# Message stage: three of four row additions moved to VectorE, the accumulator copy moved to ScalarE, and the tables and semaphores that feed them

A Trainium2 kernel in raw Bass, reviewed for correctness before it was run.

## The reference

~~~python
import numpy as np
import jax
import jax.numpy as jnp
def _softmax(x, axis=-1):
    return jax.nn.softmax(x, axis=axis)
def _gelu(x):
    return jax.nn.gelu(x, approximate=True)
def _silu(x):
    return jax.nn.silu(x)
def _sigmoid(x):
    return jax.nn.sigmoid(x)
def _layernorm(x, axis=-1, eps=1e-05):
    m = jnp.mean(x, axis=axis, keepdims=True)
    v = jnp.var(x, axis=axis, keepdims=True)
    return (x - m) / jnp.sqrt(v + eps)
def _scatter_add(tgt, idx, src, axis=0):
    return tgt.at[idx].add(src)
def _segment_sum(src, seg, n):
    return jax.ops.segment_sum(src, seg, n)
kernel_name = 'mk_gnn_resnorm_d2_gnn_r32_0ab05b'
def setup_inputs(seed: int=0):
    np.random.seed(seed)
    _w = jnp.asarray
    def _rec_inputs():
        import jax
        import jax.numpy as jnp
        _gk = jax.random.key(seed)
        x = -0.000202 + 1 * jax.random.normal(jax.random.fold_in(_gk, 1), (50000, 128), jnp.float32)
        src = jax.random.randint(jax.random.fold_in(_gk, 2), (50000,), 0, 50000, jnp.int32)
        dst = jnp.minimum((50000 * jax.random.uniform(jax.random.fold_in(_gk, 3), (50000,)) ** 2.0).astype(jnp.int32), 49999)
        _o = jnp.argsort(dst, stable=True)
        src = src[_o]
        dst = dst[_o]
        return (x, src, dst)
    x, src, dst = _rec_inputs()
    def _L0_gnn_setup():
        import jax, jax.numpy as jnp
        import numpy as np
        N_NODES = 50000
        N_EDGES = 18750
        D_IN = 128
        D_OUT = 128
        BN_EPS = 1e-05
        key = jax.random.key(seed)
        ks = jax.random.split(key, 6)
        X = jax.random.normal(ks[0], (N_NODES, D_IN), dtype=jnp.float32)
        W = jax.random.normal(ks[1], (D_IN, D_OUT), dtype=jnp.float32) * (1.0 / np.sqrt(D_IN))
        Wres = jax.random.normal(ks[2], (D_IN, D_OUT), dtype=jnp.float32) * (1.0 / np.sqrt(D_IN))
        gamma = jnp.ones((D_OUT,), dtype=jnp.float32)
        beta = jnp.zeros((D_OUT,), dtype=jnp.float32)
        src = jax.random.randint(ks[3], (N_EDGES,), 0, N_NODES, dtype=jnp.int32)
        dst = jax.random.randint(ks[4], (N_EDGES,), 0, N_NODES, dtype=jnp.int32)
        return {'X': X, 'W': W, 'Wres': Wres, 'gamma': gamma, 'beta': beta, 'src': src, 'dst': dst}
    _L0_gnn_all = _L0_gnn_setup()
    _L0_gnn_in = {k: v for k, v in _L0_gnn_all.items() if k in ('W', 'Wres', 'gamma', 'beta')}
    del _L0_gnn_all
    def _L1_gnn_setup():
        import jax, jax.numpy as jnp
        import numpy as np
        N = 50000
        E = 25000
        D = 128
        L = 2
        EPS = 1e-05
        def _layer_norm(y, g, b):
            mu = jnp.mean(y, axis=-1, keepdims=True)
            var = jnp.mean((y - mu) ** 2, axis=-1, keepdims=True)
            return (y - mu) * jax.lax.rsqrt(var + EPS) * g + b
        key = jax.random.key(seed)
        ks = jax.random.split(key, 16)
        x = jax.random.normal(ks[0], (N, D), dtype=jnp.float32)
        edge_index = jax.random.randint(ks[1], (2, E), 0, N, dtype=jnp.int64)
        s = 1.0 / np.sqrt(D)
        s2 = 1.0 / np.sqrt(2 * D)
        return {'x': x, 'edge_index': edge_index, 'W_enc': jax.random.normal(ks[2], (D, D), jnp.float32) * s, 'b_enc': jnp.zeros((D,), jnp.float32), 'msg_W1': jax.random.normal(ks[3], (L, D, 2 * D), jnp.float32) * s2, 'msg_b1': jnp.zeros((L, D), jnp.float32), 'msg_W2': jax.random.normal(ks[4], (L, D, D), jnp.float32) * s, 'msg_b2': jnp.zeros((L, D), jnp.float32), 'upd_W': jax.random.normal(ks[5], (L, D, 2 * D), jnp.float32) * s2, 'upd_b': jnp.zeros((L, D), jnp.float32), 'ln_g': jnp.ones((L, D), jnp.float32), 'ln_b': jnp.zeros((L, D), jnp.float32), 'W_out': jax.random.normal(ks[6], (D, D), jnp.float32) * s, 'b_out': jnp.zeros((D,), jnp.float32)}
    _L1_gnn_all = _L1_gnn_setup()
    _L1_gnn_in = {k: v for k, v in _L1_gnn_all.items() if k in ('W_enc', 'b_enc', 'msg_W1', 'msg_b1', 'msg_W2', 'msg_b2', 'upd_W', 'upd_b', 'ln_g', 'ln_b', 'W_out', 'b_out')}
    del _L1_gnn_all
    return {'x': x, 'src': src, 'dst': dst, 'L0_gnn_W': _L0_gnn_in['W'], 'L0_gnn_Wres': _L0_gnn_in['Wres'], 'L0_gnn_gamma': _L0_gnn_in['gamma'], 'L0_gnn_beta': _L0_gnn_in['beta'], 'L1_gnn_W_enc': _L1_gnn_in['W_enc'], 'L1_gnn_b_enc': _L1_gnn_in['b_enc'], 'L1_gnn_msg_W1': _L1_gnn_in['msg_W1'], 'L1_gnn_msg_b1': _L1_gnn_in['msg_b1'], 'L1_gnn_msg_W2': _L1_gnn_in['msg_W2'], 'L1_gnn_msg_b2': _L1_gnn_in['msg_b2'], 'L1_gnn_upd_W': _L1_gnn_in['upd_W'], 'L1_gnn_upd_b': _L1_gnn_in['upd_b'], 'L1_gnn_ln_g': _L1_gnn_in['ln_g'], 'L1_gnn_ln_b': _L1_gnn_in['ln_b'], 'L1_gnn_W_out': _L1_gnn_in['W_out'], 'L1_gnn_b_out': _L1_gnn_in['b_out']}
def reference(x, src, dst, L0_gnn_W, L0_gnn_Wres, L0_gnn_gamma, L0_gnn_beta, L1_gnn_W_enc, L1_gnn_b_enc, L1_gnn_msg_W1, L1_gnn_msg_b1, L1_gnn_msg_W2, L1_gnn_msg_b2, L1_gnn_upd_W, L1_gnn_upd_b, L1_gnn_ln_g, L1_gnn_ln_b, L1_gnn_W_out, L1_gnn_b_out):
    import jax
    import jax.numpy as jnp
    def _L0_gnn_ref(X, W, Wres, gamma, beta, src, dst):
        import jax, jax.numpy as jnp
        import numpy as np
        N_NODES = 50000
        N_EDGES = 18750
        D_IN = 128
        D_OUT = 128
        BN_EPS = 1e-05
        N = X.shape[0]
        ones_e = jnp.ones(src.shape[0], dtype=X.dtype)
        deg_out = jnp.clip(jax.ops.segment_sum(ones_e, src, num_segments=N), 1.0)
        deg_in = jnp.clip(jax.ops.segment_sum(ones_e, dst, num_segments=N), 1.0)
        norm_src = jax.lax.rsqrt(deg_out)[:, None]
        norm_dst = jax.lax.rsqrt(deg_in)[:, None]
        h = X * norm_src
        agg = jax.ops.segment_sum(h[src], dst, num_segments=N)
        agg = agg * norm_dst
        gX = jax.nn.relu(agg @ W)
        gX = gX + jax.nn.relu(X @ Wres)
        mean = jnp.mean(gX, axis=0)
        var = jnp.mean(jnp.square(gX - mean), axis=0)
        out = gamma * (gX - mean) * jax.lax.rsqrt(var + BN_EPS) + beta
        return out
    def _L1_gnn_ref(x, edge_index, W_enc, b_enc, msg_W1, msg_b1, msg_W2, msg_b2, upd_W, upd_b, ln_g, ln_b, W_out, b_out):
        import jax, jax.numpy as jnp
        import numpy as np
        N = 50000
        E = 25000
        D = 128
        L = 2
        EPS = 1e-05
        def _layer_norm(y, g, b):
            mu = jnp.mean(y, axis=-1, keepdims=True)
            var = jnp.mean((y - mu) ** 2, axis=-1, keepdims=True)
            return (y - mu) * jax.lax.rsqrt(var + EPS) * g + b
        h = x @ W_enc.T + b_enc
        row, col = (edge_index[0], edge_index[1])
        n_layers = msg_W1.shape[0]
        for l in range(n_layers):
            m = jnp.concatenate([h[row], h[col]], axis=-1)
            m = jax.nn.relu(m @ msg_W1[l].T + msg_b1[l])
            m = m @ msg_W2[l].T + msg_b2[l]
            agg = jax.ops.segment_sum(m, col, num_segments=h.shape[0])
            upd = jnp.concatenate([h, agg], axis=-1) @ upd_W[l].T + upd_b[l]
            h = _layer_norm(h + upd, ln_g[l], ln_b[l])
        return h @ W_out.T + b_out
    edge_index = jnp.stack([src, dst])
    x = _layernorm(x + _L0_gnn_ref(x, L0_gnn_W, L0_gnn_Wres, L0_gnn_gamma, L0_gnn_beta, src, dst), axis=-1)
    x = _layernorm(x + _L1_gnn_ref(x, edge_index, L1_gnn_W_enc, L1_gnn_b_enc, L1_gnn_msg_W1, L1_gnn_msg_b1, L1_gnn_msg_W2, L1_gnn_msg_b2, L1_gnn_upd_W, L1_gnn_upd_b, L1_gnn_ln_g, L1_gnn_ln_b, L1_gnn_W_out, L1_gnn_b_out), axis=-1)
    return x
_drawn_inputs = setup_inputs
def setup_inputs(seed=0):
    import zlib
    import numpy as np
    out = dict(_drawn_inputs(seed))
    spreads = {'L0_gnn_gamma': (1.0, 0.2),
     'L0_gnn_beta': (0.0, 0.1),
     'L1_gnn_b_enc': (0.0, 0.1),
     'L1_gnn_msg_b1': (0.0, 0.1),
     'L1_gnn_msg_b2': (0.0, 0.1),
     'L1_gnn_upd_b': (0.0, 0.1),
     'L1_gnn_ln_g': (1.0, 0.2),
     'L1_gnn_ln_b': (0.0, 0.1),
     'L1_gnn_b_out': (0.0, 0.1)}
    factors = {}
    for name, (base, spread) in spreads.items():
        noise = np.random.default_rng([zlib.crc32(name.encode()), seed]).standard_normal(out[name].shape)
        drawn = base * np.exp(spread * noise) if base else spread * noise
        out[name] = jnp.asarray(drawn.astype(out[name].dtype))
    for name, factor in factors.items():
        out[name] = (out[name] * factor).astype(out[name].dtype)
    return out
~~~

## The kernel before

This version passed the check below.

Parts that the change does not touch are left out, as marked.

~~~python
from contextlib import ExitStack
import concourse.bass as bass
from concourse import mybir
F32, F16, I32 = mybir.dt.float32, mybir.dt.float16, mybir.dt.int32
ALU, ACT, AX = mybir.AluOpType, mybir.ActivationFunctionType, mybir.AxisListType
P = 128
N, E, D, L = 50000, 50000, 128, 2
J = 4
CH = P * J
NC = -(-N // CH)
NPAD = NC * CH
LAST = (N - (NC - 1) * CH) // J
COLS = NC * J
TP = 392
EFULL = E // TP
EREST = E - EFULL * TP
ESPLIT = EFULL // 16 * 16
SG = 8
SNG = TP // SG
HI, HP, LO = 25, 32, 16
QT = TP // 4
NCHUNK = TP // J
S = 2 * TP
NB = S // 4
RE = 64
RC = 8
RG = 4
HR, QR, BEHIND = 3, 3, 2
ADDED, SPARE = 2, 3
XR = 4
HELD = 0
RING = 4
DB, DR = 4, 3
SHARE = 4
PRE = 48
W = P + J
EW = -(-NCHUNK // 3)
EPS = 1e-5
class Mem:
    def semaphore(self, nc, name):
        self.sems.append(nc.alloc_semaphore(self.tag + name))
# ... lines 42 to 61 left out
def parts(c):
    return LAST if is_last(c) else P
def loaded(nc, engine, at, most=2 ** 31 - 1):
    return nc.values_load_multi_w_load_instructions(
        at, engines=(engine,), min_val=0, max_val=most, skip_runtime_bounds_check_because="the table is made in range")[1]
# ... lines 67 to 72 left out
def rank_stage(nc, m, a):
    with ExitStack() as ctx:
        sem = lambda n: m.semaphore(nc, n)
        sb = lambda n, s, d=F32: ctx.enter_context(nc.sbuf_tensor(m.tag + n, s, d))
        pb = lambda n, k: ctx.enter_context(nc.psum_tensor(m.tag + n, [P, k, 512], F32))
# ... lines 78 to 102 left out
        with nc.Block() as block:
# ... lines 104 to 129 left out
            def _(dve):
# ... lines 131 to 199 left out
                nc.vector.tensor_tensor(wide[0:HI, :, :], cnt[0:HI, :].unsqueeze(1).to_broadcast([HI, HI, LO]),
                                        m.ident[0:HI, 0:HI].unsqueeze(2).to_broadcast([HI, HI, LO]), ALU.mult).then_inc(s_wide, 1)
                link(nc.vector.tensor_tensor_scan(out=run[:], data0=cnt[:], data1=m.zero_h[:, 0:1].to_broadcast([P, LO]), initial=over[:],
                                                  op0=ALU.add, op1=ALU.add))
# ... lines 204 to 218 left out
                def pick(b):
# ... lines 220 to 222 left out
                    nc.vector.tensor_tensor(picked[:, b % 2, :, :], ps_r[:, b % 2, 0:P].rearrange("p (u l) -> p u l", l=LO),
                                            hot_lo[:, b * SG:b * SG + SG, :], ALU.mult).then_inc(s_pick, 1)
                    dve.wait_ge(s_pick, b + 1)
                    nc.vector.tensor_reduce(m.pos[:, b * SG:b * SG + SG], picked[:, b % 2, :, :], AX.X, ALU.add).then_inc(s_pos, 1)
# ... lines 227 to 335 left out
def place_stage(nc, m, x):
    R = 4
    with ExitStack() as ctx:
        sem = lambda n: m.semaphore(nc, n)
        sb = lambda n, s, d=F32: ctx.enter_context(nc.sbuf_tensor(m.tag + n, s, d))
        pb = lambda n: ctx.enter_context(nc.psum_tensor(m.tag + n, [P, 512], F32))
# ... lines 342 to 349 left out
        with nc.Block() as block:
# ... lines 351 to 366 left out
            def _(dve):
# ... lines 368 to 372 left out
                def scale(c):
# ... lines 374 to 378 left out
                    nc.vector.tensor_tensor(rows(h), rows(xin), m.norm[0:k, 0, c * J:(c + 1) * J].unsqueeze(2).to_broadcast([k, J, D]),
                                            ALU.mult).then_inc(s_h, 1)
                for g in range(SNG):
                    if g >= 2:
# ... lines 383 to 445 left out
def plan_stage(nc, m):
    K = TP // 4
    with ExitStack() as ctx:
        sem = lambda n: m.semaphore(nc, n)
        sb = lambda n, s, d=F32: ctx.enter_context(nc.sbuf_tensor(m.tag + n, s, d))
        pb = lambda n, k: ctx.enter_context(nc.psum_tensor(m.tag + n, [P, k, 512], F32))
# ... lines 452 to 479 left out
        with nc.Block() as block:
            @block.gpsimd
            def _(pool):
# ... lines 483 to 492 left out
                for e in range(PRE):
                    nc.gpsimd.indirect_dma_start(
                        out=m.ring[:, e * W:e * W + P], out_offset=None, in_=m.table_h[:, :],
                        in_offset=bass.IndirectOffsetOnAxis(ap=m.esrc[:, e:e + 1], axis=0)).then_inc(s_row, 16)
                pool.wait_ge(s_row, 16 * PRE)
            @block.vector
            def _(dve):
# ... lines 500 to 556 left out
                link(nc.vector.tensor_tensor(sen_row[:, 1:1 + TP], sen_row[:, 1:1 + TP], row_n[:, 1:1 + TP], ALU.add))
                dve.sem_inc(s_rows, 1)
                link(nc.vector.tensor_copy(ended_in[:, 3:3 + TP], sen_row[0:1, 1:1 + TP]))
                link(nc.vector.tensor_scalar(ended_in[:, 3:3 + TP], ended_in[:, 3:3 + TP], 2, None, ALU.arith_shift_right))
                for k in range(3):
                    nc.vector.tensor_tensor(same[:, k, :], ended_in[:, k:k + TP], ended_in[:, 3:3 + TP], ALU.is_equal)
                link(nc.vector.tensor_scalar(m.where[:], ended_in[:, 3:3 + TP], 2, None, ALU.arith_shift_left))
                for k in range(3):
                    link(nc.vector.tensor_tensor(m.where[:], m.where[:], same[:, k, :], ALU.add))
                link(nc.vector.tensor_scalar(ends[:, 4, 0:NCHUNK], ended_in[:, 3:3 + TP].rearrange("o (c j) -> o c j", j=4)[:, :, 3], 1.0, 2.0, ALU.add, ALU.mult))
                dve.wait_ge(s_cols, 1)
                for k in range(4):
                    for q in range(3):
                        nc.vector.tensor_copy(cols[:, k, q:q + 1], ps_c[0:K, q, k * P:k * P + 1])
                    nc.vector.tensor_copy(cnt_w[:, k, :], ps_c[0:K, 2, k * P:(k + 1) * P])
                    link(nc.vector.tensor_copy(cols[:, k, 3:4], ps_s[0][0:K, 0, k * P:k * P + 1]))
                    nc.vector.tensor_scalar(ended[:, k, :], step[0:K, :], cols[:, k, 0:1], None, ALU.is_gt)
                    nc.vector.tensor_scalar(ended1[:, k, :], step[0:K, :], cols[:, k, 1:2], None, ALU.is_gt)
                    nc.vector.tensor_scalar(full[:, k, :], bound[:], cols[:, k, 3:4], None, ALU.is_gt)
# ... lines 576 to 611 left out
                table = m.steps[:].rearrange("o (b k) -> o b k", k=2)
                def pack(to, bits, fields, first):
                    link(nc.vector.tensor_copy(to, fields[0]))
                    for k, field in enumerate(fields[1:]):
# ... lines 616 to 620 left out
                link(nc.vector.tensor_scalar(reach, reach, 1, None, ALU.add))
                pack(table[:, :, 1], 5, [reach] + [of(3, j) for j in range(4)], 7)
                for j in range(1, J):
                    done = nc.vector.scalar_tensor_tensor(out=far[:, j - 1, :], in0=of(1, 0), scalar=-1.0, in1=of(1, j), op0=ALU.mult, op1=ALU.add)
                link(done)
                link(nc.vector.tensor_copy(m.wins[:, 0:NB], far[:, 0, :]))
                for j in range(2, J):
                    link(nc.vector.scalar_tensor_tensor(out=m.wins[:, 0:NB], in0=far[:, j - 1, :], scalar=2 * j - 2, in1=m.wins[:, 0:NB],
                                                        op0=ALU.logical_shift_left, op1=ALU.bitwise_or))
                spots, added = (t[:].rearrange("o (b k) -> o b k", k=2) for t in (m.spots, m.added))
                nc.vector.tensor_scalar(spots[:, 0:NB, 1], of(3, 0), float(P), None, ALU.mult)
                link(nc.vector.tensor_tensor(far[:, 2, :], far[:, 2, :], of(3, 0), ALU.add))
                nc.vector.tensor_scalar(spots[:, 1:NB, 0], far[:, 2, 0:NB - 1], float(P), None, ALU.mult)
                for j in range(ADDED):
                    done = nc.vector.tensor_scalar(added[:, 0:NB, j], of(2, j), float(W), None, ALU.mult)
                link(done)
                nc.vector.tensor_copy(m.slots[:, 0:NB], table[:, :, 1])
                link(nc.vector.tensor_scalar(tf[:, 2, :], sen_row[0:1, 1:1 + TP].rearrange("o (c j) -> o c j", j=4)[:, :, 3], 1.0, None, ALU.add))
                link(nc.vector.tensor_copy(ends[:, 0, 0:NCHUNK], tf[:, 2, :]))
# ... lines 640 to 649 left out
            def _(pe):
# ... lines 651 to 690 left out
                R = S // 7
# ... lines 692 to 696 left out
            def _(act):
                R = S // 7
                act.wait_ge(s_flat, 1)
                nc.scalar.copy(flat[:, 0:4, :].rearrange("r k e -> r (k e)"), ps_s[1][0:R, 0, :]).then_inc(s_flat_t, 1)
                nc.scalar.copy(flat[:, 4:7, :].rearrange("r k e -> r (k e)"), ps_s[1][0:R, 1, 0:3 * P]).then_inc(s_flat_t, 1)
                act.wait_ge(s_flat_t, 2)
                act.dma_start(m.table_d.rearrange("o (k r e) -> r (o k) e", k=7, r=R), flat[:]).then_inc(s_d, 16)
                act.wait_ge(s_d, 16)
def edge_stage(nc, m, table, agg, x):
    F, AR, first = P + 1, 3, PRE // 4
    where = lambda j: (j // 2) * 512 + (j % 2) * W
    with ExitStack() as ctx:
        sem = lambda n: m.semaphore(nc, n)
        sb = lambda n, s, d=F32: ctx.enter_context(nc.sbuf_tensor(m.tag + n, s, d))
        pb = lambda n, k, b=2: ctx.enter_context(nc.psum_tensor(m.tag + n, [P, b, k], F32))
# ... lines 712 to 726 left out
        with nc.Block() as block:
            @block.sync
            def _(sp):
# ... lines 730 to 733 left out
                for c in range(NCHUNK):
                    if c % 24 == 0:
                        ends = load(mybir.EngineType.SP, m.chunk_end[0:1, c // 3:c // 3 + 8])
                    at, to = c % RC, turn_back(c)
                    sp.wait_ge(s_chain, third(ends, c) if c < NCHUNK - 1 else S)
                    sp.dma_start(agg[to * P:(to + 1) * P, :], acc[:, at * J * W:(at + 1) * J * W]).then_inc(s_out[c % 2], 16)
                    sp.dma_start(m.deg[:, 1, to * J:(to + 1) * J], acc[:, at * J * W:(at + 1) * J * W].rearrange("p (j w) -> p j w", w=W)[:, :, D],
                                 allow_slow_non_contiguous=True).then_inc(s_out[c % 2], 16)
# ... lines 742 to 745 left out
            def _(pool):
                pool.sem_inc(s_prow, first)
                def landed(g):
                    pool.wait_ge(s_row[g % RG], 64 * (g // RG + 1 - first // RG))
                    pool.sem_inc(s_prow, 1)
                for g in range(first, NCHUNK):
                    if g >= RE // 4:
                        k = g - RE // 4
                        if k % 24 == 0:
                            ends = load(mybir.EngineType.Pool, m.tile_end[0:1, k // 3:k // 3 + 8])
                        pool.wait_ge(s_seg, third(ends, k))
                        pool.sem_inc(s_go, 1)
                    for j in range(4):
                        e = 4 * g + j
                        nc.gpsimd.indirect_dma_start(
                            out=ring[:, e % RE * W:e % RE * W + P], out_offset=None, in_=table[:, :],
                            in_offset=bass.IndirectOffsetOnAxis(ap=m.esrc[:, e:e + 1], axis=0)).then_inc(s_row[g % RG], 16)
                    if g >= first + RG - 2:
                        landed(g - (RG - 2))
# ... lines 765 to 767 left out
            def _(dve):
                nc.vector.memset(acc[:], 0.0).then_inc(s_zero, 1)
                dve.wait_ge(s_zero, 1)
                slots = {}
# ... lines 772 to 776 left out
                def chain(i):
# ... lines 778 to 783 left out
                    for j in range(4):
# ... lines 785 to 788 left out
                        nc.vector.scalar_tensor_tensor(out=to, in0=to, scalar=m.keep[:, s:s + 1], in1=ps_a[:, i % AR, where(j):where(j) + F],
                                                       op0=ALU.mult, op1=ALU.add).then_inc(s_chain, 1)
                def relu_x(c):
                    dve.wait_ge(s_res, c + 1)
# ... lines 793 to 797 left out
                for i in range(NB + lag + 2):
# ... lines 799 to 802 left out
                    if i >= 5 and i % 2 == 1:
                        relu_x((i - 5) // 2)
                dve.wait_ge(s_n, RC + NCHUNK)
                nc.vector.tensor_scalar(m.norm[:, 1, :], m.deg[:, 1, :], 1.0, None, ALU.max).then_inc(s_root, 1)
                dve.wait_ge(s_root, 2)
                nc.vector.reciprocal(m.norm[:, 1, :], m.norm[:, 1, :])
            @block.scalar
            def _(act):
# ... lines 811 to 814 left out
                def copy_x(c):
                    act.wait_ge(s_flip_x, c + 1)
                    if c >= 2:
                        act.wait_ge(s_res, c - 1)
                    nc.scalar.copy(x_t[:, c % 2, :], ps_x[:, 0, :]).then_inc(s_x_t, 1)
                def keep(c):
                    act.wait_ge(s_r, c + 1)
# ... lines 822 to 882 left out
                    if i % 2 == 0 and i // 2 < NC:
                        flip_x(i // 2)
                    if i % 2 == 1 and i >= 3:
                        product_x((i - 3) // 2)
def message_stage(nc, m, table, table_q, agg):
    with ExitStack() as ctx:
        sem = lambda n: m.semaphore(nc, n)
        sb = lambda n, s, d=F32: ctx.enter_context(nc.sbuf_tensor(m.tag + n, s, d))
        pb = lambda n, b: ctx.enter_context(nc.psum_tensor(m.tag + n, [P, b, 512], F32))
        ring = m.ring
        q_ring, d_ring = sb("q_ring", [P, RC * CH]), sb("d_ring", [P, DR, DB * CH], F16)
        onehot, turned, msg = sb("onehot", [P, HR, 4, P]), sb("turned", [P, QR, CH]), sb("msg", [P, QR, CH])
        acc = sb("acc", [P, (4 * RC + 2 * SPARE) * P])
        ps_m, ps_a = pb("ps_m", QR), pb("ps_a", QR)
        s_row, s_d = [sem(f"s_row{r}") for r in range(RG)], [sem(f"s_d{r}") for r in range(DR)]
        s_q, s_q_first, s_out = [sem("s_q0"), sem("s_q1")], sem("s_q_first"), [sem("s_out0"), sem("s_out1")]
        s_prow, s_n, s_zero, s_hot, s_turned, s_pq, s_add, s_msg, s_seg, s_win, s_go = (sem(n) for n in (
            "s_prow", "s_n", "s_zero", "s_hot", "s_turned", "s_pq", "s_add", "s_msg", "s_seg", "s_win", "s_go"))
        turn_back = lambda c: NC - 1 - c
        third = lambda words, k: (words[k // 3 % 8] >> (k % 3 * 10)) & 1023
        tile = lambda t, i, j: t[:, i % QR, j * P:(j + 1) * P]
        with nc.Block() as block:
            @block.sync
            def _(sp):
                for c in range(RC):
                    sp.dma_start(q_ring[:, c * CH:(c + 1) * CH], chunk(table_q, turn_back(c))).then_inc(s_q[0] if c else s_q_first, 16)
                sp.wait_ge(s_q_first, 16)
                sp.sem_inc(s_n, 1)
                sp.wait_ge(s_q[0], 16 * (RC - 1))
                sp.sem_inc(s_n, RC - 1)
                def landed(c):
                    sp.wait_ge(s_out[c % 2], 16 * (c // 2 + 1) + (16 * SPARE * (c // RC) if c % 2 == 0 else 0))
                    if c + RC < NCHUNK:
                        sp.wait_ge(s_q[c % 2], 16 * (c // 2 + 1) + (16 * (RC - 1) if c % 2 == 0 else 0))
                    sp.sem_inc(s_n, 1)
                def store(c, tiles, at):
                    to = turn_back(c) * P
                    sp.dma_start(agg[to:to + P, tiles[0] * P:(tiles[-1] + 1) * P], acc[:, at]).then_inc(s_out[c % 2], 16)
                for c in range(NCHUNK):
                    if c % 24 == 0:
                        ends = loaded(nc, mybir.EngineType.SP, m.batch_end[0:1, c // 3:c // 3 + 8])
                    at = c % RC
                    if c % RC == 0 and c:
                        spots = loaded(nc, mybir.EngineType.SP, m.where[0:1, c * J:c * J + SPARE], S - 1)
                    sp.wait_ge(s_win, third(ends, c) if c < NCHUNK - 1 else 2 * NB)
                    if c % RC == 0 and c:
                        for j in range(SPARE):
                            store(c, [j], bass.ds((spots[j] % J + SPARE - j) // J * (4 * RC * P) + j * P, P))
                        store(c, [SPARE], slice(SPARE * P, CH))
                    else:
                        store(c, range(J), slice(at * CH, (at + 1) * CH))
                    if c + RC < NCHUNK:
                        sp.dma_start(q_ring[:, at * CH:(at + 1) * CH], chunk(table_q, turn_back(c + RC))).then_inc(s_q[c % 2], 16)
                    if c >= 1:
                        landed(c - 1)
                landed(NCHUNK - 1)
            @block.gpsimd
            def _(pool):
# ... lines 941 to 943 left out
                for g in range(NCHUNK):
                    if g >= RE // 4:
                        k = g - RE // 4
                        if k % 24 == 0:
                            ends = loaded(nc, mybir.EngineType.Pool, m.tile_end[0:1, k // 3:k // 3 + 8])
                        pool.wait_ge(s_add, third(ends, k))
                        pool.sem_inc(s_go, 1)
                    for j in range(4):
                        e = 4 * g + j
                        nc.gpsimd.indirect_dma_start(
                            out=ring[:, e % RE * W:e % RE * W + P], out_offset=None, in_=table[:, :],
                            in_offset=bass.IndirectOffsetOnAxis(ap=m.esrc[:, e:e + 1], axis=0)).then_inc(s_row[g % RG], 16)
                    if g >= RG - 2:
                        landed(g - (RG - 2))
                for g in range(NCHUNK - (RG - 2), NCHUNK):
                    landed(g)
            @block.vector
            def _(dve):
                nc.vector.memset(acc[:], 0.0).then_inc(s_zero, 1)
                for b in range(QR):
                    nc.vector.memset(ps_a[:, b, :], 0.0).then_inc(s_zero, 1)
                dve.wait_ge(s_zero, 1)
                word = {}
                def fetch(i):
                    if i % 4 == 0:
                        word["rows", i // 4 % 2] = loaded(nc, mybir.EngineType.DVE, m.added[0:1, 2 * i:2 * i + 8], (RE - 1) * W)
                    if i % 4 == 0:
                        word["spots", i // 4 % 2] = loaded(nc, mybir.EngineType.DVE, m.spots[0:1, 2 * i:2 * i + 8], (4 * RC + SPARE - 1) * P)
                def row_at(i, j):
                    return word["rows", i // 4 % 2][i % 4 * 2 + j]
                def spot(i, k):
                    return word["spots", i // 4 % 2][i % 4 * 2 + k]
                def hot(i):
                    if i >= HR:
                        dve.wait_ge(s_seg, i - HR + 1)
                    nc.vector.tensor_tensor(onehot[:, i % HR, :, :], m.iota[:, 0:P].unsqueeze(1).to_broadcast([P, 4, P]),
                                            m.drel[:, 4 * i:4 * i + 4].unsqueeze(2).to_broadcast([P, 4, P]), ALU.is_equal).then_inc(s_hot, 1)
                def add_rows(i):
                    rows = [ring[:, bass.ds(row_at(i, j), P)] for j in range(ADDED)]
                    for at in rows:
                        nc.vector.lower_ap(at)
                    dve.wait_ge(s_pq, i + 1)
                    for j in range(ADDED):
                        last = nc.vector.tensor_tensor(tile(ps_m, i, j), tile(ps_m, i, j), rows[j], ALU.add)
                    last.then_inc(s_add, 1)
                def move(i):
                    carried, first, others = (acc[:, at] for at in (bass.ds(spot(i, 0), P), bass.ds(spot(i, 1), P), bass.ds(spot(i, 1) + P, CH - P)))
                    for at in (carried, first, others):
                        nc.vector.lower_ap(at)
                    dve.wait_ge(s_seg, i + 1)
                    if i >= 1:
                        dve.wait_ge(s_win, 2 * i)
                    nc.vector.scalar_tensor_tensor(out=first, in0=carried, scalar=m.keep[:, 4 * i:4 * i + 1], in1=tile(ps_a, i, 0),
                                                   op0=ALU.mult, op1=ALU.add).then_inc(s_win, 1)
                    nc.vector.tensor_copy(others, ps_a[:, i % QR, P:CH]).then_inc(s_win, 1)
                fetch(0)
                hot(0)
                for i in range(NB + BEHIND):
                    if i >= BEHIND:
                        move(i - BEHIND)
                    if i + 1 < NB:
                        fetch(i + 1)
                        hot(i + 1)
                    if i < NB:
                        add_rows(i)
            @block.scalar
            def _(act):
                def load_drel(g):
                    if g >= DR:
                        act.wait_ge(s_turned, 2 * DB * (g - DR + 1))
                    act.dma_start(d_ring[:, g % DR, :], m.table_d[0:1, g * DB * CH:(g + 1) * DB * CH].to_broadcast([P, DB * CH])).then_inc(s_d[g % DR], 16)
                def turn(i):
                    g = i // DB
                    if i % DB == 0:
                        if g + DR - 1 < NB // DB:
                            load_drel(g + DR - 1)
                        act.wait_ge(s_d[g % DR], 16 * (g // DR + 1))
                    if i >= QR:
                        act.wait_ge(s_pq, i - QR + 1)
                    to = turned[:, i % QR, :]
                    nc.scalar.activation(to, d_ring[:, g % DR, i % DB * CH:(i % DB + 1) * CH], ACT.Abs, bias=m.minus_lane[:]).then_inc(s_turned, 1)
                    act.wait_ge(s_turned, 2 * i + 1)
                    nc.scalar.activation(to, to, ACT.Relu, bias=m.one[:], scale=-1.0).then_inc(s_turned, 1)
                for g in range(DR - 1):
                    load_drel(g)
                turn(0)
                turn(1)
                for i in range(NB):
                    if i + 2 < NB:
                        turn(i + 2)
                    act.wait_ge(s_add, i + 1)
                    if i >= QR:
                        act.wait_ge(s_seg, i - QR + 1)
                    nc.scalar.activation(msg[:, i % QR, :], ps_m[:, i % QR, :], ACT.Relu).then_inc(s_msg, 1)
            @block.tensor
            def _(pe):
                word, spots = {}, {}
                def combine(i):
                    if i % 2 == 0:
                        word[0] = loaded(nc, mybir.EngineType.PE, m.steps[0:1, 2 * i:2 * i + 4])
                    k = i % 2 * 2
                    landed = [nc.tensor.compute_val(word[0][k + u] & 127) for u in range(2)]
                    rows = {j: ring[:, bass.ds(word[0][k] // (1 << (7 + 6 * j)) % 64 * W, P)] for j in range(ADDED, J)}
                    slots = [q_ring[:, bass.ds(word[0][k + 1] // (1 << (7 + 5 * j)) % 32 * P, P)] for j in range(J)]
# ... lines 1048 to 1057 left out
                def segment(i):
                    if i % 4 == 0:
                        spots[0] = loaded(nc, mybir.EngineType.PE, m.wins[0:1, i:i + 4])
                    to = [tile(ps_a, i, 0)] + [ps_a[:, i % QR, bass.ds(spots[0][i % 4] // (1 << (2 * j - 2)) % J * P, P)] for j in range(1, J)]
                    for at in to[1:]:
                        nc.tensor.lower_ap(at)
                    pe.wait_ge(s_hot, i + 1)
                    pe.wait_ge(s_msg, i + 1)
                    if i >= QR:
                        pe.wait_ge(s_win, 2 * (i - QR + 1))
                    else:
                        pe.wait_ge(s_zero, 2 + i)
                    for j in range(J):
                        last = nc.tensor.matmul(to[j], tile(msg, i, j), onehot[:, i % HR, j, :], start=j == 0, stop=True, skip_group_check=True)
                    last.then_inc(s_seg, 1)
                for i in range(NB + BEHIND):
                    if i >= BEHIND:
                        segment(i - BEHIND)
                    if i < NB:
# ... lines 1077 to 1097 left out
def conv_stage(nc, m):
    with ExitStack() as ctx:
        sem = lambda n: m.semaphore(nc, n)
        sb = lambda n, ring=2: ctx.enter_context(nc.sbuf_tensor(m.tag + n, [P, ring, CH], F32))
        pb = lambda n: ctx.enter_context(nc.psum_tensor(m.tag + n, [P, 2, CH], F32))
        r_in, g_t = (sb(n, RING) for n in ("r_in", "g_t"))
        sum_a = ctx.enter_context(nc.sbuf_tensor(m.tag + "sum_a", [P, RING, J * W], F32))
# ... lines 1105 to 1109 left out
        with nc.Block() as block:
            @block.sync
            def _(sp):
                def load(c, b, turn):
                    if reused(c, RING):
                        sp.wait_ge(s_agg, c - (RING - 1))
                    sp.dma_start(sum_a[:, b, :], m.table_s[bass.ds(c * P, P), :]).then_inc(s_sa[b], 16)
                def load_r(c, b, turn):
                    if b == HELD:
                        return
                    if reused(c, RING):
                        sp.wait_ge(s_g, c - (RING - 1))
                    sp.dma_start(r_in[:, b, :], m.table_r[bass.ds(c * P, P), :]).then_inc(s_r[b], 16)
                def store(c, b, turn):
                    if b == HELD:
                        return
                    sp.wait_ge(s_g, c + 1)
                    sp.dma_start(m.table_g[bass.ds(c * P, P), :], g_t[:, b, :]).then_inc(s_store[b], 16)
                pipelined(sp, [(load, 0), (load_r, 1), (store, 5)])
                for b in range(RING):
# ... lines 1130 to 1132 left out
            def _(pool):
                wide = lambda b: sum_a[:, b, :].rearrange("p (j w) -> p j w", w=W)
                def scale(c, b, turn):
# ... lines 1136 to 1138 left out
                    nc.gpsimd.tensor_tensor(rows(agg[:, b, :]), wide(b)[:, :, 0:D],
                                            m.norm[:, 1, bass.ds(c * J, J)].unsqueeze(2).to_broadcast([P, J, D]), ALU.mult).then_inc(s_agg, 1)
                pipelined(pool, [(scale, 0)])
            @block.vector
# ... lines 1143 to 1163 left out
            def _(act):
                def copy_agg(c, b, turn):
                    act.wait_ge(s_flip_a, c + 1)
                    if reused(c, 2):
                        act.wait_ge(s_conv, c - 1)
                    nc.scalar.copy(agg_t[:, b % 2, :], ps_a[:, b % 2, :]).then_inc(s_agg_t, 1)
                pipelined(act, [(copy_agg, 0)])
            @block.tensor
# ... lines 1172 to 1185 left out
def node_stage(nc, m, x, out, layer):
    conv, final = layer < 0, layer == L - 1
    nxt = layer + 1
    with ExitStack() as ctx:
        sem = lambda n: m.semaphore(nc, n)
        sems = lambda n: [sem(f"{n}{b}") for b in range(RING)]
        sb = lambda n, ring=RING: ctx.enter_context(nc.sbuf_tensor(m.tag + n, [P, ring, CH], F32))
        small = lambda n, k: ctx.enter_context(nc.sbuf_tensor(m.tag + n, [P, 2, J, k], F32))
        one = lambda n, k: ctx.enter_context(nc.sbuf_tensor(m.tag + n, [P, k], F32))
        pbank = lambda n, k: ctx.enter_context(nc.psum_tensor(m.tag + n, [P, k, CH], F32))
# ... lines 1196 to 1216 left out
        with nc.Block() as block:
            @block.sync
            def _(sp):
                if conv:
                    sp.wait_ge(s_pad, 1)
                def load(c, b, turn):
                    if reused(c, RING):
                        sp.wait_ge(s_sum, c - (RING - 1))
                    if not (conv and b == HELD):
                        sp.dma_start(in_a[:, b, :], (m.table_g if conv else m.table_t)[bass.ds(c * P, P), :]).then_inc(s_a[b], 16)
                    if conv:
                        if reused(c, RING):
                            sp.wait_ge(s_y, c - (RING - 1))
                        sp.dma_start(in_x[0:parts(c), b, :], chunk_rows(x, c)).then_inc(s_x[b], 16)
                    else:
                        sp.dma_start(in_z[:, b, :], m.table_z[layer][bass.ds(c * P, P), :]).then_inc(s_z[b], 16)
                def load_x1(c, b, turn):
                    if reused(c, RING):
                        sp.wait_ge(s_proj, c - (RING - 1))
                    sp.dma_start(in_x[:, b, :], m.table_z[0][bass.ds(c * P, P), :]).then_inc(s_x[b], 16)
                def store(c, b, turn):
                    if final:
# ... lines 1239 to 1241 left out
                    sp.wait_ge(s_z_t, c + 1)
                    sp.dma_start(m.table_z[nxt][bass.ds(c * P, P), :], z_t[:, b, :]).then_inc(s_store["z"][b], 16)
                    sp.wait_ge(s_out_p, c + 1)
                    sp.dma_start(chunk(m.table_p[nxt], c), p_out[:, b, :]).then_inc(s_store["p"][b], 16)
# ... lines 1246 to 1250 left out
            def _(pool):
                def add_bias(c, b, turn):
                    pool.wait_ge(s_x[b], turn * 16 + 16)
                    nc.gpsimd.tensor_tensor(rows(in_x[:, b, :]), rows(in_x[:, b, :]), over_j(bias[:]), ALU.add).then_inc(s_added, 1)
                def make_extra(c, b, turn):
                    if reused(c, RING):
                        pool.wait_ge(s_y, c - (RING - 1))
                    nc.gpsimd.tensor_tensor(rows(extra[:, b, :]), over_j(m.ub2[:, layer, :]),
                                            m.deg[:, 1, bass.ds(c * J, J)].unsqueeze(2).to_broadcast([P, J, D]), ALU.mult).then_inc(s_extra_m, 1)
                    pool.wait_ge(s_extra_m, c + 1)
                    nc.gpsimd.tensor_tensor(rows(extra[:, b, :]), rows(extra[:, b, :]), over_j(m.bu[:, layer, :]), ALU.add).then_inc(s_extra, 1)
                if conv:
                    pool.wait_ge(s_bias, 2)
# ... lines 1264 to 1267 left out
            def _(act):
# ... lines 1269 to 1295 left out
                def copy_z(c, b, turn):
                    act.wait_ge(s_flip_z, c + 1)
                    if reused(c, RING):
                        act.wait_ge(s_proj, c - (RING - 1))
                        if not final:
                            act.wait_ge(s_store["z"][b], turn * 16)
                    nc.scalar.copy(z_t[:, b, :], ps_t[:, b % 2, :]).then_inc(s_z_t, 1)
                def evacuate_q(c, b, turn):
                    act.wait_ge(s_proj, c + 1)
                    if reused(c, RING):
                        act.wait_ge(s_store["q"][b], turn * 16)
                    nc.scalar.copy(q_out[:, b, :], ps_q[:, b % 2, :]).then_inc(s_out_q, 1)
                def store_q(c, b, turn):
                    act.wait_ge(s_out_q, c + 1)
# ... lines 1310 to 1374 left out
            def _(dve):
# ... lines 1376 to 1399 left out
                def make_v(c, b, turn):
                    dve.wait_ge(s_proj, c + 1)
                    if reused(c, RING):
                        dve.wait_ge(s_res, c * J - J * (RING - 1))
                    nc.vector.tensor_tensor(rows(v[:, b, :]), rows(ps_q[:, b % 2, :]), over_j(m.bout[:]), ALU.add).then_inc(s_v, 1)
                def statistics(src, st, ready, s_stat, c, b):
                    dve.wait_ge(ready, c + 1)
# ... lines 1407 to 1416 left out
                def offset_y(c, b, turn):
# ... lines 1418 to 1420 left out
                    nc.vector.scalar_tensor_tensor(out=shift[:, b % 2, :, :], in0=mv[:, b % 2, :, 0:1], scalar=-1.0, in1=rstd[:, b % 2, :, :],
                                                   op0=ALU.mult, op1=ALU.mult).then_inc(s_shift, 1)
                stats_y = lambda c, b, turn: statistics(y, st, s_y, s_stat, c, b)
                moments_y = lambda c, b, turn: moments(st, mv, s_stat, s_aggr, c, b)
# ... lines 1425 to 1428 left out
                def evacuate_p(c, b, turn):
                    dve.wait_ge(s_proj, c + 1)
                    if reused(c, RING):
                        dve.wait_ge(s_store["p"][b], turn * 16)
                    nc.vector.tensor_tensor(rows(p_out[:, b, :]), rows(ps_p[:, b % 2, :]), over_j(m.bp[:, nxt, :]), ALU.add).then_inc(s_out_p, 1)
                if final:
                    pipelined(dve, [(invert_y, 3), (invert_v, 8), (make_y, 1), (make_v, 6), (stats_y, 1), (stats_v, 6), (moments_y, 1), (moments_v, 6)])
# ... lines 1436 to 1439 left out
def build(nc, a, out):
    m = Mem()
    table = lambda n, r, w: nc.dram_tensor(n, [r, w], F32, kind="Internal").ap()
    m.table_h = table("table_h", NPAD, D)
    m.table_g, m.table_r = table("table_g", NC * P, CH), table("table_r", NC * P, CH)
    m.table_p, m.table_q = ([table(f"table_{k}{l}", NPAD, D) for l in range(L)] for k in "pq")
    m.table_z = [table(f"table_z{l}", NC * P, CH) for l in range(L)]
    m.table_d = nc.dram_tensor("table_d", [1, S * P], F16, kind="Internal").ap()
    m.table_s, m.table_t = table("table_s", NC * P, J * W), table("table_t", NC * P, CH)
    with ExitStack() as ctx:
        sb = lambda n, s, d=F32: ctx.enter_context(nc.sbuf_tensor(n, s, d))
        m.steps, m.slots = sb("steps", [1, 2 * NB], I32), sb("slots", [1, NB + 4], I32)
        m.chunk_end, m.tile_end, m.batch_end = (sb(n, [1, EW + 7], I32) for n in ("chunk_end", "tile_end", "batch_end"))
        m.wins, m.where = sb("wins", [1, NB + 4], I32), sb("where", [1, TP], I32)
        m.spots, m.added = sb("spots", [1, 2 * NB + 8], I32), sb("added", [1, 2 * NB + 8], I32)
        m.esrc, m.elocal = sb("esrc", [P, TP], I32), sb("elocal", [P, TP])
        m.v1, m.v2, m.src_low, m.src_high, m.pos, m.pos_low, m.pos_high = (
            sb(n, [P, TP]) for n in ("v1", "v2", "src_low", "src_high", "pos", "pos_low", "pos_high"))
        m.cnt, m.incl = sb("cnt", [P, HI * LO]), sb("incl", [P, HI * LO])
        m.minus_drel = sb("minus_drel", [P, S])
        m.keep, m.drel, m.ident_h = sb("keep", [P, S]), sb("drel", [P, S], F16), sb("ident_h", [P, P], F16)
        m.deg, m.norm = sb("deg", [P, 2, COLS]), sb("norm", [P, 2, COLS])
        m.ident, m.upper, m.lane, m.eps = sb("ident", [P, P]), sb("upper", [P, P]), sb("lane", [P, 1]), sb("eps", [P, 1])
        m.minus_lane, m.one = sb("minus_lane", [P, 1]), sb("one", [P, 1])
# ... lines 1464 to 1479 left out
        with nc.sbuf_tensor("held", [P, slot_uses(RING, HELD) * CH], F32) as m.held:
# ... lines 1481 to 1486 left out
def kernel(**inputs):
# ... lines 1488 to 1492 left out
    for name, value in inputs.items():
        value = np.ascontiguousarray(value)
        arrays[f"in_{name}"] = value
        a[name] = nc.dram_tensor(f"in_{name}", value.shape, mybir.dt.from_np(value.dtype), kind="ExternalInput").ap()
    out = nc.dram_tensor("out_0", (N, D), F32, kind="ExternalOutput").ap()
# ... lines 1498 to 1500 left out
~~~

## The change

The change rebalances the message stage. TensorE now adds only the fourth gathered row tile of a batch, and VectorE adds the other three in PSUM (`ADDED = 3`), with the offset table `m.added` widened to four words a batch. To make room on VectorE, the copy of the last three segment tiles from PSUM to `acc` moves to ScalarE under a new semaphore `s_copied`. That semaphore counts one per batch, so `batch_end` and the waits of SP, TensorE and VectorE are restated in batches.

~~~diff
--- before.py
+++ after.py
@@ -25,9 +25,9 @@
 RE = 64
 RC = 8
 RG = 4
 HR, QR, BEHIND = 3, 3, 2
-ADDED, SPARE = 2, 3
+ADDED, SPARE = 3, 3
 XR = 4
 HELD = 0
 RING = 4
 DB, DR = 4, 3
@@ -562,9 +562,9 @@
                     nc.vector.tensor_tensor(same[:, k, :], ended_in[:, k:k + TP], ended_in[:, 3:3 + TP], ALU.is_equal)
                 link(nc.vector.tensor_scalar(m.where[:], ended_in[:, 3:3 + TP], 2, None, ALU.arith_shift_left))
                 for k in range(3):
                     link(nc.vector.tensor_tensor(m.where[:], m.where[:], same[:, k, :], ALU.add))
-                link(nc.vector.tensor_scalar(ends[:, 4, 0:NCHUNK], ended_in[:, 3:3 + TP].rearrange("o (c j) -> o c j", j=4)[:, :, 3], 1.0, 2.0, ALU.add, ALU.mult))
+                link(nc.vector.tensor_scalar(ends[:, 4, 0:NCHUNK], ended_in[:, 3:3 + TP].rearrange("o (c j) -> o c j", j=4)[:, :, 3], 1, None, ALU.add))
                 dve.wait_ge(s_cols, 1)
                 for k in range(4):
                     for q in range(3):
                         nc.vector.tensor_copy(cols[:, k, q:q + 1], ps_c[0:K, q, k * P:k * P + 1])
@@ -626,9 +626,9 @@
                 link(nc.vector.tensor_copy(m.wins[:, 0:NB], far[:, 0, :]))
                 for j in range(2, J):
                     link(nc.vector.scalar_tensor_tensor(out=m.wins[:, 0:NB], in0=far[:, j - 1, :], scalar=2 * j - 2, in1=m.wins[:, 0:NB],
                                                         op0=ALU.logical_shift_left, op1=ALU.bitwise_or))
-                spots, added = (t[:].rearrange("o (b k) -> o b k", k=2) for t in (m.spots, m.added))
+                spots, added = m.spots[:].rearrange("o (b k) -> o b k", k=2), m.added[:].rearrange("o (b k) -> o b k", k=4)
                 nc.vector.tensor_scalar(spots[:, 0:NB, 1], of(3, 0), float(P), None, ALU.mult)
                 link(nc.vector.tensor_tensor(far[:, 2, :], far[:, 2, :], of(3, 0), ALU.add))
                 nc.vector.tensor_scalar(spots[:, 1:NB, 0], far[:, 2, 0:NB - 1], float(P), None, ALU.mult)
                 for j in range(ADDED):
@@ -888,8 +888,9 @@
     with ExitStack() as ctx:
         sem = lambda n: m.semaphore(nc, n)
         sb = lambda n, s, d=F32: ctx.enter_context(nc.sbuf_tensor(m.tag + n, s, d))
         pb = lambda n, b: ctx.enter_context(nc.psum_tensor(m.tag + n, [P, b, 512], F32))
+        s_copied = sem("s_copied")
         ring = m.ring
         q_ring, d_ring = sb("q_ring", [P, RC * CH]), sb("d_ring", [P, DR, DB * CH], F16)
         onehot, turned, msg = sb("onehot", [P, HR, 4, P]), sb("turned", [P, QR, CH]), sb("msg", [P, QR, CH])
         acc = sb("acc", [P, (4 * RC + 2 * SPARE) * P])
@@ -923,9 +924,9 @@
                         ends = loaded(nc, mybir.EngineType.SP, m.batch_end[0:1, c // 3:c // 3 + 8])
                     at = c % RC
                     if c % RC == 0 and c:
                         spots = loaded(nc, mybir.EngineType.SP, m.where[0:1, c * J:c * J + SPARE], S - 1)
-                    sp.wait_ge(s_win, third(ends, c) if c < NCHUNK - 1 else 2 * NB)
+                    sp.wait_ge(s_copied, third(ends, c) if c < NCHUNK - 1 else NB)
                     if c % RC == 0 and c:
                         for j in range(SPARE):
                             store(c, [j], bass.ds((spots[j] % J + SPARE - j) // J * (4 * RC * P) + j * P, P))
                         store(c, [SPARE], slice(SPARE * P, CH))
@@ -965,13 +966,13 @@
                 dve.wait_ge(s_zero, 1)
                 word = {}
                 def fetch(i):
                     if i % 4 == 0:
-                        word["rows", i // 4 % 2] = loaded(nc, mybir.EngineType.DVE, m.added[0:1, 2 * i:2 * i + 8], (RE - 1) * W)
-                    if i % 4 == 0:
                         word["spots", i // 4 % 2] = loaded(nc, mybir.EngineType.DVE, m.spots[0:1, 2 * i:2 * i + 8], (4 * RC + SPARE - 1) * P)
+                    if i % 2 == 0:
+                        word["rows"] = loaded(nc, mybir.EngineType.DVE, m.added[0:1, 4 * i:4 * i + 8], (RE - 1) * W)
                 def row_at(i, j):
-                    return word["rows", i // 4 % 2][i % 4 * 2 + j]
+                    return word["rows"][i % 2 * 4 + j]
                 def spot(i, k):
                     return word["spots", i // 4 % 2][i % 4 * 2 + k]
                 def hot(i):
                     if i >= HR:
@@ -986,17 +987,17 @@
                     for j in range(ADDED):
                         last = nc.vector.tensor_tensor(tile(ps_m, i, j), tile(ps_m, i, j), rows[j], ALU.add)
                     last.then_inc(s_add, 1)
                 def move(i):
-                    carried, first, others = (acc[:, at] for at in (bass.ds(spot(i, 0), P), bass.ds(spot(i, 1), P), bass.ds(spot(i, 1) + P, CH - P)))
-                    for at in (carried, first, others):
+                    carried, first = (acc[:, bass.ds(spot(i, k), P)] for k in range(2))
+                    for at in (carried, first):
                         nc.vector.lower_ap(at)
                     dve.wait_ge(s_seg, i + 1)
                     if i >= 1:
-                        dve.wait_ge(s_win, 2 * i)
+                        dve.wait_ge(s_win, i)
+                        dve.wait_ge(s_copied, i)
                     nc.vector.scalar_tensor_tensor(out=first, in0=carried, scalar=m.keep[:, 4 * i:4 * i + 1], in1=tile(ps_a, i, 0),
                                                    op0=ALU.mult, op1=ALU.add).then_inc(s_win, 1)
-                    nc.vector.tensor_copy(others, ps_a[:, i % QR, P:CH]).then_inc(s_win, 1)
                 fetch(0)
                 hot(0)
                 for i in range(NB + BEHIND):
                     if i >= BEHIND:
@@ -1007,8 +1008,9 @@
                     if i < NB:
                         add_rows(i)
             @block.scalar
             def _(act):
+                word = {}
                 def load_drel(g):
                     if g >= DR:
                         act.wait_ge(s_turned, 2 * DB * (g - DR + 1))
                     act.dma_start(d_ring[:, g % DR, :], m.table_d[0:1, g * DB * CH:(g + 1) * DB * CH].to_broadcast([P, DB * CH])).then_inc(s_d[g % DR], 16)
@@ -1023,19 +1025,30 @@
                     to = turned[:, i % QR, :]
                     nc.scalar.activation(to, d_ring[:, g % DR, i % DB * CH:(i % DB + 1) * CH], ACT.Abs, bias=m.minus_lane[:]).then_inc(s_turned, 1)
                     act.wait_ge(s_turned, 2 * i + 1)
                     nc.scalar.activation(to, to, ACT.Relu, bias=m.one[:], scale=-1.0).then_inc(s_turned, 1)
+                def copy(i):
+                    if i % 4 == 0:
+                        word[0] = loaded(nc, mybir.EngineType.Activation, m.spots[0:1, 2 * i:2 * i + 8], (4 * RC + SPARE - 1) * P)
+                    others = acc[:, bass.ds(word[0][i % 4 * 2 + 1] + P, CH - P)]
+                    nc.scalar.lower_ap(others)
+                    act.wait_ge(s_win, i + 1)
+                    nc.scalar.copy(others, ps_a[:, i % QR, P:CH]).then_inc(s_copied, 1)
                 for g in range(DR - 1):
                     load_drel(g)
                 turn(0)
                 turn(1)
                 for i in range(NB):
                     if i + 2 < NB:
                         turn(i + 2)
+                    if i >= BEHIND:
+                        copy(i - BEHIND)
                     act.wait_ge(s_add, i + 1)
                     if i >= QR:
                         act.wait_ge(s_seg, i - QR + 1)
                     nc.scalar.activation(msg[:, i % QR, :], ps_m[:, i % QR, :], ACT.Relu).then_inc(s_msg, 1)
+                for i in range(NB - BEHIND, NB):
+                    copy(i)
             @block.tensor
             def _(pe):
                 word, spots = {}, {}
                 def combine(i):
@@ -1063,9 +1076,9 @@
                         nc.tensor.lower_ap(at)
                     pe.wait_ge(s_hot, i + 1)
                     pe.wait_ge(s_msg, i + 1)
                     if i >= QR:
-                        pe.wait_ge(s_win, 2 * (i - QR + 1))
+                        pe.wait_ge(s_copied, i - QR + 1)
                     else:
                         pe.wait_ge(s_zero, 2 + i)
                     for j in range(J):
                         last = nc.tensor.matmul(to[j], tile(msg, i, j), onehot[:, i % HR, j, :], start=j == 0, stop=True, skip_group_check=True)
@@ -1450,9 +1463,9 @@
         sb = lambda n, s, d=F32: ctx.enter_context(nc.sbuf_tensor(n, s, d))
         m.steps, m.slots = sb("steps", [1, 2 * NB], I32), sb("slots", [1, NB + 4], I32)
         m.chunk_end, m.tile_end, m.batch_end = (sb(n, [1, EW + 7], I32) for n in ("chunk_end", "tile_end", "batch_end"))
         m.wins, m.where = sb("wins", [1, NB + 4], I32), sb("where", [1, TP], I32)
-        m.spots, m.added = sb("spots", [1, 2 * NB + 8], I32), sb("added", [1, 2 * NB + 8], I32)
+        m.spots, m.added = sb("spots", [1, 2 * NB + 8], I32), sb("added", [1, 4 * NB], I32)
         m.esrc, m.elocal = sb("esrc", [P, TP], I32), sb("elocal", [P, TP])
         m.v1, m.v2, m.src_low, m.src_high, m.pos, m.pos_low, m.pos_high = (
             sb(n, [P, TP]) for n in ("v1", "v2", "src_low", "src_high", "pos", "pos_low", "pos_high"))
         m.cnt, m.incl = sb("cnt", [P, HI * LO]), sb("incl", [P, HI * LO])
~~~

## The check

The check is the build for the chip, then a run in the instruction-level simulator with its race detector on. The run must end, and the outputs must be finite and agree with the reference within bounds. The ways it can end:

A. it passes
B. a data race: two accesses to the same memory (SBUF, PSUM or DRAM) that nothing orders, a PSUM bank conflict among them
C. a semaphore race: a wait that different increments can meet, or an increment or clear that is not ordered with a wait and can change what the wait sees
D. deadlock or hang: instructions wait on each other for ever, whether the build finds the cycle, the simulator stops, or the run times out
E. NaN or inf turns up in an output or on the way
F. wrong values: finite, but they differ from the reference by more than the check allows
G. a read of memory that was never written or still holds another tile's data, or an access out of bounds
H. the build refuses the kernel: no space, an operand or instruction that the hardware rules do not allow, or a check of the builder such as low-precision accumulation
I. the chip stops the program with an error

## The review, before the run

**Row offsets on VectorE (least trusted).** The old `fetch` kept two generations under `word["rows", i // 4 % 2]`. The new one keeps a single `word["rows"]`, reloaded when `i % 2 == 0`. The driving loop is unchanged: it calls `fetch(i + 1)` and `hot(i + 1)` first, then `add_rows(i)`.

- i = 0: `fetch(1)` loads nothing, and `add_rows(0)` uses words 0..2, which is right.
- i = 1: `fetch(2)` loads `m.added[0:1, 8:16]`, the words of batches 2 and 3. `row_at(1, j)` then returns `word["rows"][4 + j]`, that is `m.added[12 + j]`, the rows of batch 3.

Every odd batch from 1 to 193 therefore adds the rows of batch i + 2. Only batch 195 is right among the odd ones, because `fetch(196)` is never called. That is 97 of 196 batches. `spots` keeps its two generations and is correct.

**What orders those reads.** Gathers write `ring`. Pool waits on `s_row` and raises `s_prow` once per group of four tiles. TensorE waits for the groups its batch needs, and VectorE follows through `dve.wait_ge(s_pq, i + 1)`.

That chain covers the rows of batch i only. About 392 tiles over 196 batches is two tiles a batch, and up to four where destinations are dense. Rows of batch i + 2 thus lie about four to eight tiles ahead, usually in a later group.

Nothing on VectorE's path waits for that group, and for the first 16 groups Pool issues gathers without waiting for `s_add`. The gather's write and the VectorE read of the same ring slot are unordered, whichever comes first. The values would be wrong as well, but the race comes before any comparison of outputs. The ring already holds finite rows from the edge stage, so NaN is unlikely.

**`acc`.** `move(i)` waits for `s_win >= i` and `s_copied >= i`, so both writers of batch i − 1 are finished before `carried` is read. `copy(i)` waits for `s_win >= i + 1`. Safe. Reuse after a store still passes through `s_n`, TensorE, `s_seg` and `s_win`.

**`ps_a`.** VectorE reads the first quarter of the bank, then ScalarE reads the rest after `s_win`. TensorE rewrites the bank after `pe.wait_ge(s_copied, i - QR + 1)`. The two readers never share a bank at one time: `move(i + 1)` uses another bank and also waits for `copy(i)`. Safe.

**Counts.** `s_copied` gets 194 increments in the loop and 2 in the tail, 196 = NB in all. SP's last wait is NB. `ends[:, 4]` drops its factor of two, matching one increment a batch, and at most 196 fits the 10 bits of `third`. Safe.

**Deadlock.** ScalarE at trip i waits for `move(i − 2)`. That needs `segment(i − 2)`, whose message came at ScalarE's trip i − 2, and `copy(i − 3)`, done at trip i − 1. `turn` runs two batches ahead. No cycle.

**ScalarE's table.** `copy` loads `m.spots` at `i % 4 == 0` and uses it in order with no look-ahead, so one generation is enough.

**Shapes and unwritten words.** `m.added` is `[1, 4 * NB]`; the last load is 4·194 to 4·194 + 8 = 784, in bounds. Column 3 of each batch is written by no visible line, yet the load brings it into a register. No address uses it, so this is a small risk unless the simulator objects to the load itself.

**TensorE.** `range(ADDED, J)` leaves row 3 at bits 25 to 30 of the step word, which fits. Ring slots are released by `s_add`, raised after the last addition of each batch. VectorE holds 24 table registers where it held 32, so register pressure there falls.

Chances: A 2%, B 72%, C 1%, D 1%, E 1%, F 18%, G 3%, H 2%, I 0%.

Forecast: B

## The result

The version failed with a data race.

~~~text
RaceCondition: Single-core race (core 0)
READ(ring) without proper synchronization with prior op WRITE(ring) that updates edges0_s_row1 to 16, but this READ only waited on edges0_s_row1 >= 0 since its last clear or decrement (1272 increments before that are not counted). The prior op is SDMA packets on SWDGE queue 0 (qPoolDynamic) engines 0,1,2,3,4,5,6,7,8,9,10,11,12,13,14,15 (#396 on engine 0).
Prior Instruction I-40243 :  PL DMACopy out=[dt.float32@ring_set+528:[[8448, 128], [1, 128]]] in=[dt.float32@table_p0_set:[[128, 50176], [1, 128]], dt.int32@esrc_set+4:[[392, 128], [1, 1]], R[Pool_last_index_40241]] queue=qPoolDynamic mode=Copy oob_is_err=True cce_op=AluOpType.bypass single_packet=False ant_dge_precooked=False  update:S[edges0_s_row1]+=16
Current Instruction I-42196 : DVE TensorTensor out=[dt.float32@edges0_ps_m_set+640:[[1536, 128], [1, 128]]] in=[dt.float32@edges0_ps_m_set+640:[[1536, 128], [1, 128]], dt.float32@ring_set:R[DVE_tmp_42188][[8448, 128], [1, 128]]] op=AluOpType.add 
~~~

## The repair

A later version passed the same check. Against the failing version:

~~~diff
--- before.py
+++ after.py
@@ -963,21 +963,21 @@
                 nc.vector.memset(acc[:], 0.0).then_inc(s_zero, 1)
                 for b in range(QR):
                     nc.vector.memset(ps_a[:, b, :], 0.0).then_inc(s_zero, 1)
                 dve.wait_ge(s_zero, 1)
                 word = {}
                 def fetch(i):
                     if i % 4 == 0:
                         word["spots", i // 4 % 2] = loaded(nc, mybir.EngineType.DVE, m.spots[0:1, 2 * i:2 * i + 8], (4 * RC + SPARE - 1) * P)
                     if i % 2 == 0:
-                        word["rows"] = loaded(nc, mybir.EngineType.DVE, m.added[0:1, 4 * i:4 * i + 8], (RE - 1) * W)
+                        word["rows", i // 2 % 2] = loaded(nc, mybir.EngineType.DVE, m.added[0:1, 4 * i:4 * i + 8], (RE - 1) * W)
                 def row_at(i, j):
-                    return word["rows"][i % 2 * 4 + j]
+                    return word["rows", i // 2 % 2][i % 2 * 4 + j]
                 def spot(i, k):
                     return word["spots", i // 4 % 2][i % 4 * 2 + k]
                 def hot(i):
                     if i >= HR:
                         dve.wait_ge(s_seg, i - HR + 1)
                     nc.vector.tensor_tensor(onehot[:, i % HR, :, :], m.iota[:, 0:P].unsqueeze(1).to_broadcast([P, 4, P]),
                                             m.drel[:, 4 * i:4 * i + 4].unsqueeze(2).to_broadcast([P, 4, P]), ALU.is_equal).then_inc(s_hot, 1)
                 def add_rows(i):
                     rows = [ring[:, bass.ds(row_at(i, j), P)] for j in range(ADDED)]
~~~

## Why

The fault is the meeting of one table generation with a loop that looks ahead. In the failing version `fetch` ends with `if i % 2 == 0:` and stores its load in `word["rows"]`. `row_at` reads `word["rows"][i % 2 * 4 + j]`. The loop that drives them calls `fetch(i + 1)` and `hot(i + 1)` before `add_rows(i)`.

At i = 0, `fetch(1)` loads nothing, so `add_rows(0)` uses the words of batch 0. At i = 1, `fetch(2)` replaces `word["rows"]` with `m.added[0:1, 8:16]`, the words of batches 2 and 3. `add_rows(1)` then takes entry 4 + j, which is `m.added[12 + j]`, the row offsets of batch 3. The same happens at every odd i up to 193, because `fetch(i + 1)` still runs there: 97 of the 196 batches.

The tool's addresses fit this. The prior write goes to `ring_set+528`, and 528 / W = 528 / 132 = 4. Its index column is `esrc_set+4`, so it is tile e = 4: group g = 1, j = 0, counted on `s_row[1]`. The reader's PSUM operand is `ps_m_set+640` with a row of 1536 elements, which is 512 + 128: bank 1, second quarter. So i % 3 = 1 and j = 1. The first such trip is i = 1, an odd trip, where the offset is `m.added[13]`, belonging to batch 3.

VectorE's only wait in `add_rows(i)` is `dve.wait_ge(s_pq, i + 1)`. As far as the printed lines show, it follows TensorE's work on batch i and so covers the gather groups up to those that batch needed. A row of batch i + 2 can belong to a gather group that no one upstream has waited for. The message says exactly that: the read "only waited on edges0_s_row1 >= 0". VectorE's progress does not hold Pool back here, since Pool's loop waits on `s_add` only from `g >= RE // 4`, that is g = 16.

The repair changes two lines. It stores into `word["rows", i // 2 % 2]` and reads from the same key. At i = 1, `fetch(2)` fills generation 1 while `add_rows(1)` reads generation 0. At i = 3, `fetch(4)` refills generation 0, whose last reader was `add_rows(1)`. Each batch now reads its own rows, which the existing `s_pq` wait covers.

This is a cure and does not merely silence the check. No wait was added, the operand itself became the right one, and the later version also passed the comparison of outputs.

The rest of the change is not involved. `s_copied`, `copy` on ScalarE, the rescaled `ends[:, 4]`, the wider `m.added` with its unused fourth word, and `ADDED = 3` all stand unchanged in the version that passed.

Two things stay open. The value held in the offset register is not printed, and TensorE's wait for gathered rows lies in omitted lines. That the reported read is trip 1, and not a later trip on bank 1, is therefore very likely and not proved. How far the outputs would have been off with the detector disabled was not run.

## On a chip

Yes, it would do harm: by the code alone, 97 of 196 batches take their row offsets from the batch two later, so the sums would use wrong rows whatever the timing. Where that gather is still in flight the read could also see old or partly landed bytes, since the Trainium skill's "DMA: Bandwidth & Descriptors" says that only the full semaphore count means the data has landed. No run on a chip is shown.

## The review in hindsight

The review named both the fault and the letter. The deciding step was to set the load against the call order at i = 1: "`fetch(2)` loads `m.added[0:1, 8:16]`, the words of batches 2 and 3", followed by `row_at(1, j)` returning the words of batch 3. The tool's report, on bank 1 and tile 4, fits that very trip.

It then separated race from wrong values by asking what orders the mistaken read. It found that `dve.wait_ge(s_pq, i + 1)` "covers the rows of batch i only". Without that question the same slip would have looked like letter F, since the values are wrong too. It also noted that Pool issues its first 16 groups without waiting for `s_add`, so VectorE's progress does not hold those gathers back.

Its smaller suspicion, the fourth word of each batch in `m.added`, which no visible line writes, is closed by the later version: that word is still loaded in the version that passed, so the simulator did not object to the load. The parts it called safe, `acc`, `ps_a` and the `s_copied` counts, are unchanged there as well.

## What to carry to other kernels

When a table is loaded ahead of its use, count its generations against the look-ahead: if `fetch(i + 1)` runs before the use of i, the words of i must survive that load. Recheck this whenever the number of entries per load changes, and walk the first odd and even trips by hand.

A wrong index into a ring filled by DMA can show up first as a race, because the waits are placed for the slot that should have been read and need not cover another. Before adding a wait, check whether the operand is the intended one.
